# A change to a kernel

A Trainium2 kernel in raw Bass. Each change is traced through the code before it is run; then its result is given, and at the end why.

## The inputs

From the reference program:

~~~python
kernel_name = 'mk_recurrent_d2_jaxref_r8_34a7ce'
~~~

The reference program's inputs, by name, type and shape:

~~~text
L0_attn_x: float32 [4, 1024, 128]
L0_attn_k1: float32 [16, 128]
L0_attn_k2: float32 [16, 128]
L0_attn_k3: float32 [16, 128]
L0_attn_a1: float32 [16, 64, 1]
L0_attn_a2: float32 [16, 64, 1]
L0_attn_b1: float32 [16, 64, 1]
L0_attn_b2: float32 [16, 64, 1]
L0_attn_c: float32 [16, 64, 1]
L0_attn_value_weight: float32 [16, 128, 64]
L0_attn_output_weight: float32 [16, 128, 64]
L0_ffn_norm_w: float32 [128]
L0_ffn_w_macro: float32 [4, 128]
L0_ffn_w_micro: float32 [4, 2, 128]
L0_ffn_w1: float32 [8, 256, 128]
L0_ffn_w2: float32 [8, 128, 256]
L1_attn_rby: float32 [3]
L1_attn_Wq: float32 [128, 128]
L1_attn_bq: float32 [128]
L1_attn_Wk: float32 [128, 128]
L1_attn_bk: float32 [128]
L1_attn_Wv: float32 [128, 128]
L1_attn_bv: float32 [128]
L1_attn_Wo: float32 [128, 128]
L1_attn_bo: float32 [128]
L1_attn_ln_gamma: float32 [128]
L1_attn_ln_beta: float32 [128]
L1_ffn_wqkv: float32 [2, 128, 1536]
L1_ffn_q_scale: float32 [2, 64]
L1_ffn_k_scale: float32 [2, 64]
L1_ffn_wo: float32 [2, 512, 128]
L1_ffn_ln_g: float32 [2, 128]
L1_ffn_ln_b: float32 [2, 128]
L1_ffn_w1: float32 [2, 128, 682]
L1_ffn_b1: float32 [2, 682]
L1_ffn_w2: float32 [2, 341, 128]
L1_ffn_b2: float32 [2, 128]
~~~

## The kernel

This version passes the check below. Parts that the changes do not touch are left out, as marked.

~~~python
from contextlib import ExitStack
import numpy as np
import concourse.bass as bass
from concourse import mybir
from concourse.alu_op_type import AluOpType as ALU
ACT = mybir.ActivationFunctionType
F32 = mybir.dt.float32
BF16 = mybir.dt.bfloat16
I32 = mybir.dt.int32
AX = mybir.AxisListType.X
B, N, W = 4, 1024, 128
P = 128
T = N // P
HALF = 512
H0, A0 = 16, 64
NPOS = 64
HA = H0 * A0
CH = HA // P
E, F = 8, 256
NG, EPG = 4, 2
LOOPS = 2
FC = E * F // P
H1, DK = 16, 8
GH, NGRP = 4, 4
PARTS_W = 6
Q_STACK = (0, 0, 0, 1, 1, 2)
K_STACK = ((0, 3), (3, 2), (5, 1))
STACK = DK * 6
PIECES_M = 2
HALVES = 2 * NGRP
UNITS = HALVES * T
MPH = 32
AHEAD = MPH + 12
HL, DL, WIN = 8, 64, 64
INNER = HL * DL
HID = W * 4 * 2 // 3
DEPTH = 2
HC = [(c, min(P, HID - c)) for c in range(0, HID, P)]
KEYS = 2 * WIN
TWO_PI = 2.0 * np.pi
MAGIC = 1.5 * 2.0 ** 23
RSQRT_SEED = float(0x5F3759DF)
PM = 0.1 * float(np.sin(2.0 * np.pi * 0.25))
EPS_ADAPTIVE = 0.1 * float(np.sin(2.0 * np.pi * 0.5))
ENGINES = 4
def build(nc, d, out):
    with ExitStack() as ctx:
        def sb(name, shape, dt=F32):
            return ctx.enter_context(nc.sbuf_tensor(name, shape, dt))
        def sem(name):
            return ctx.enter_context(nc.semaphore(name))
        PS = ctx.enter_context(nc.psum_tensor("PS", [P, 8, HALF], F32))
        def pair(i):
            return PS[:, i:i + 2, :].rearrange("p a n -> p (a n)")
        res = {}
        for name, shape, dt in RESIDENT:
            res[name] = sb(name, [P] + list(shape), dt)
        ident, upper, last_row, ones = res["ident"], res["upper"], res["last_row"], res["ones"]
        shift, shift_in = res["shift"], res["shift_in"]
        identb = sb("identb", [P, P], BF16)
        band = sb("band", [P, 2, KEYS], BF16)
        p1 = sb("p1", [P, T, H0])
        p2e = sb("p2e", [P, T, H0])
        pe_tok = sb("pe_tok", [P, T, W])
        rot_c = sb("rot_c", [P, DEPTH, T, 2, DL])
        rot_s = sb("rot_s", [P, DEPTH, T, 2, DL])
        sc = sb("sc", [P, 16])
        cq, ofac, epsr = sc[:, 0:1], sc[:, 1:2], sc[:, 2:3]
        bqc = sc[:, 4:5]
        gam = sb("gam", [P, W])
        x_in = sb("x_in", [P, T, W])
        xf = sb("xf", [P, T, W])
        s_at = sb("s_at", [P, T, W])
        zz = sb("zz", [P, T, W])
        x1 = sb("x1", [P, T, W])
        xn2 = sb("xn2", [P, T, W])
        tmp = sb("tmp", [P, T, W])
        tmp2 = sb("tmp2", [P, T, W])
        xa, s1 = s_at, zz
        xn = xn2
        xT = sb("xT", [P, N])
        st6 = sb("st6", [P, T, 6])
        mv = sb("mv", [P, T, 2])
        var = sb("var", [P, T])
        nr_y = sb("nr_y", [P, T])
        nr_t = sb("nr_t", [P, T])
        nmr = sb("nmr", [P, T])
        arena = sb("arena", [P, 22528])
        used = [0]
        def take(shape, dt=F32, at=None):
            n = int(np.prod(shape))
            words = n if dt == F32 else (n + 1) // 2
            if at is None:
                at = used[0]
                used[0] += words
            assert at + words <= 22528, (shape, at, words)
            v = arena[:, at:at + words]
            if dt == BF16:
                v = v.bitcast(BF16)
            names = " ".join(f"d{i}" for i in range(len(shape)))
            return v.rearrange(f"p ({names}) -> p {names}", **{f"d{i}": s for i, s in enumerate(shape)})
        nrow = take([N])
        u_a = take([2, N])
        u_k = take([2, N])
        sinb = take([2, N])
        ang = take([T, W // 2])
        ang_k = take([T, W // 2])
        rot_src = take([T, 4, DL])
        p2s = take([T, H0])
        band_f = take([2, KEYS])
        one_f = take([2, N], BF16)
        used[0] = 0
        cl = take([T, 48])
        ex = take([T, 48])
        rsum = take([T, H0])
        alpha = take([T, H0])
        den0 = take([T, H0])
        Aw = take([T, H0])
        Bw = take([T, H0])
        cv = take([2, HA])
        csb = take([2, HA])
        ub = take([2, HA])
        o_all = take([T, HA])
        oT = take([2, CH, P])
        l0_end = used[0]
        used[0] = 0
        hs = take([8, HALF])
        ym = take([4, T // 2, W])
        used[0] = l0_end
        lr = take([T, 12])
        re = take([T, 12])
        rp = take([T, 12])
        rsm = take([T, 5])
        rinv = take([T, 5])
        cmp1 = take([T, NG, NG])
        cmp2 = take([T, NG, NG])
        rank = take([T, NG])
        selw = take([T, NG])
        sw = take([T])
        um = take([T, NG])
        ue = take([T, NG])
        first = take([T, NG])
        comb = take([T, NG, EPG])
        xr0, xr0T = xf, x1[:].rearrange("p t w -> p (t w)")
        used[0] = 0
        QS = take([NGRP, 2, N], BF16)
        KS = take([NGRP, 2, N], BF16)
        vaug = take([T, H1, 32])
        pb_at = used[0]
        pb = take([8, N])
        at = pb_at
        qkf = take([2, N], F32, at); at += 2 * N
        qkr = take([2, N], F32, at); at += 2 * N
        qk3 = take([2, 3, N], BF16, at)
        on = tmp[:].rearrange("p t w -> p (t w)")
        den_t = tmp2[:].rearrange("p t w -> p (t w)")
        o_t = xT[:]
        mxp = take([2, GH, T // 2, 2])
        mneg = take([2, MPH // 2])
        msp = take([2, PIECES_M, P], BF16)
        used[0] = 0
        kT = take([4, WIN + N])
        qT = take([4, N])
        vl = take([T, INNER])
        vz = take([T, INNER])
        ssq = take([T, 2 * HL])
        rq = take([T, 2 * HL])
        rqt = take([T, 2 * HL])
        ml = take([2, 2, 4])
        sl = take([3, 2, 4])
        rl = take([3, 2, 4])
        after = used[0]
        pl = take([3, 2, 4, KEYS])
        pt = take([2, 2, 4, P])
        olT = x_in[:].rearrange("p (q c) n -> p q c n", c=4)
        part = [take([2 * INNER], F32, after + i * 2 * INNER) for i in range(4)]
        hT = take([N], F32, after + 4 * 2 * INNER)
        flat = [v[:].rearrange("p t w -> p (t w)") for v in (tmp, x_in, s_at, tmp2)]
        qk_a = part[0:2] + flat[0:2]
        qk_b = flat[2:4]
        qk_sq = part[2:4]
        used[0] = 4 * (WIN + N)
        gl = take([2, N])
        hg = take([3, N])
        names = """out_gone xnT_ps xnT lg clipped ex rs den_ps ab v_ps cv u cum_ps csb t1 o oT_ps oT s_ps s
        xr xrT_ps xrT rt rt_read rt_in rt_ex up_ps hs y ym z g0 xn2
        xa xaT_ps xaT q_ps k_ps v1_ps qkf bf1 r1 bf2 bf3 vaug scr_w qs_loaded0 qs_loaded1 qs_loaded2 qs_loaded3 mx_ps mx mneg mT_ps msp m_scr m_row
        st_ps p pv on on_moved otn xab op_ps x2 s1
        sh_ps hsh hcp_v hT_ps hT hT_late qkv_ps sq rotb rqe qkr kq_ps kq vl s_lps ml p_exp pn ssq ssq_ok rq0 rot vz ptd pt_ps pt o_lps olT ol_ps xf
        ffn_tile g_ps a_ps gl hg y2_ps xb gfin obuf
        cleared dve_step act_step arrive""".split()
        l0_names = names[1:names.index("xn2")]
        S = {n: sem(n) for n in names}
        go, x_loaded, out_done, xn_tiles = sem("go"), sem("x_loaded"), sem("out_done"), sem("xn_tiles")
        S0 = {n: sem(n) for n in "w_loaded k_loaded one_set one_w dve0 act0 u_ready sn p_ps p_read2".split()}
        def stepper(eng, s):
            n = [0]
            def link(ins):
                n[0] += 1
                ins.then_inc(s, 1)
                eng.wait_ge(s, n[0])
            return link
        up_ring = []
        for k in range(2 * LOOPS):
            for e in range(E):
                if k in (1, 2) and e == 3:
                    up_ring.append(("xT", k + 1, 0))
                if k in (1, 2) and e == 4:
                    up_ring.append(("rt", k + 1, 0))
                for c in ((0, 1, 2, 3) if e == 0 else (2 * e + 2, 2 * e + 3) if e + 1 < E else ()):
                    up_ring.append(("up", k, c))
        up_at = {v: i for i, v in enumerate(up_ring)}
        def up_bank(kind, k, c):
            return up_at[kind, k, c] % 4
        ring = []
        for h in range(HALVES):
            for n in range(MPH):
                ring.append(("mx", h, n))
                if n == 1 and 2 <= h:
                    ring.append(("mT", h - 1, 0))
            if h == 0 or h == HALVES - 1:
                ring.append(("mT", h, 0))
        ring_at = {v: i for i, v in enumerate(ring)}
        def ring_bank(kind, h, n):
            return 5 + ring_at[kind, h, n] % 3
        def bc(v, shape, axis):
            return v.unsqueeze(axis).broadcast_to(shape)
        def meet(eng, b):
            eng.drain().then_inc(S["arrive"], 1)
            eng.wait_ge(go, b + 1)
        block = ctx.enter_context(nc.Block())
        @block.sync
        def _(sp):
            for name, _, _ in RESIDENT:
                sp.dma_start(res[name][:], d[name]).then_inc(S0["w_loaded"], 16)
            sp.dma_start(nrow, d["nrow"]).then_inc(S0["k_loaded"], 16)
            sp.dma_start(rot_src, d["rot_src"]).then_inc(S0["k_loaded"], 16)
            sp.dma_start(band_f, d["band"]).then_inc(S0["k_loaded"], 16)
            sp.wait_ge(S0["one_set"], 1)
            sp.dma_start(d["scr_1"], one_f[0:PIECES_M]).then_inc(S0["one_w"], 16)
            sp.wait_ge(S0["one_w"], 16)
            scr_q, scr_k, scr_m = d["scr_q"], d["scr_k"], d["scr_m"]
            sp.dma_start(x_in[:], d["x"][0].rearrange("(t p) w -> p t w", p=P)).then_inc(x_loaded, 16)
            sp.sem_inc(S["out_gone"], 1)
            with sp.Fori(0, B) as b:
                x_next = d["x"][bass.ds(b + 1, 1)].rearrange("a (t p) w -> p (a t) w", p=P)
                ob_ = out[bass.ds(b, 1)].rearrange("a (t p) w -> p (a t) w", p=P)
                for qk in range(2):
                    for i in range(3):
                        sp.wait_ge(S["bf%d" % (i + 1)], qk + 1)
                        sp.dma_start((scr_k if qk else scr_q)[:, i], qk3[:, qk, i, :]).then_inc(S["scr_w"], 16)
                sp.wait_ge(S["scr_w"], 16 * PARTS_W)
                def load_group(g):
                    for r in range(2):
                        heads_q = scr_q[GH * g:GH * g + GH].rearrange("(s r) i c n -> r i c s n", r=2)[r]
                        heads_k = scr_k[GH * g:GH * g + GH].rearrange("(s r) i c n -> r i c s n", r=2)[r]
                        for i, piece in enumerate(Q_STACK):
                            sp.dma_start(QS[64 * r + DK * i:64 * r + DK * i + DK, g], heads_q[piece])\
                                .then_inc(S["qs_loaded%d" % g], 16)
                        i = 0
                        for row, count in K_STACK:
# ... lines 262 to 267 left out
                def load_max(h):
                    g, hq = h // 2, h % 2
                    sp.wait_ge(S["msp"], h + 1)
                    if h >= 2:
                        sp.wait_ge(S["m_row"], 32 * h)
                    sp.dma_start(scr_m[h % 2].rearrange("i (r c) -> r i c", c=P), msp[0:MPH // 2, h % 2])\
                        .then_inc(S["m_scr"], 16)
                    sp.wait_ge(S["m_scr"], 16 * (h + 1))
                    rows = scr_m[h % 2].rearrange("i (s r n) -> r i s n", r=2, n=HALF)
                    for r in range(2):
                        sp.dma_start(QS[64 * r + STACK:64 * r + STACK + PIECES_M, g, :, HALF * hq:HALF * hq + HALF],
                                     rows[r]).then_inc(S["m_row"], 16)
                def move_out(g):
                    sp.wait_ge(S["on"], 2 * g + 2)
                    for j in range(GH):
                        h = GH * g + j
                        sp.dma_start(o_t[DK * h:DK * h + DK], on[32 * j:32 * j + DK]).then_inc(S["on_moved"], 16)
                        sp.dma_start(den_t[DK * h:DK * h + DK], on[32 * j + DK:32 * j + 2 * DK])\
                            .then_inc(S["on_moved"], 16)
# ... lines 287 to 351 left out
                    for t in range(T + 2):
                        u = l * T + t
                        if t < T:
                            v = qk_a[u % 4]
                            pool.wait_ge(S["rotb"], u + 1)
                            pool.tensor_tensor(v, v, qk_b[u % 2], ALU.add).then_inc(S["rot"], 1)
                        if t >= 2:
                            k = u - 2
                            pool.wait_ge(S["rot"], k + 1)
                            pool.wait_ge(S["rqe"], k + 1)
                            v = qk_a[k % 4][:, INNER:].rearrange("p (h c) -> p h c", c=DL)
                            pool.tensor_tensor(v, v, bc(rq[:, t - 2, HL:], [P, HL, DL], 2), ALU.mult)\
                                .then_inc(S["qkr"], 1)
                    if l == 0:
                        pool.wait_ge(S["x2"], T)
                        pool.tensor_tensor(s1[:], s1[:], bc(gam[:], [P, T, W], 1), ALU.mult).then_inc(S["s1"], 1)
                        pool.wait_ge(S["s1"], 1)
                        pool.tensor_tensor(s1[:], s1[:], bc(res["ln_beta"][:], [P, T, W], 1), ALU.add)\
                            .then_inc(S["s1"], 1)
                    pool.wait_ge(S["xf"], (2 * l + 1) * T)
                    pool.wait_ge(S["hT"], 4 * l + 4)
                    pool.tensor_tensor(tmp2[:], xf[:], bc(res["b2f"][:, l], [P, T, W], 1), ALU.add)\
                        .then_inc(S["xb"], 1)
                meet(pool, b)
        @block.scalar
        def _(act):
            act.wait_ge(S0["dve0"], 1)
            for i in range(2):
                for c in range(CH):
                    n = i * CH + c
                    act.wait_ge(S0["u_ready"], n + 1)
                    if n >= 2:
                        act.wait_ge(S0["p_ps"], n - 1)
                    act.activation(sinb[:, n % 2], u_a[:, n % 2], ACT.Sin, scale=6.283185).then_inc(S0["sn"], 1)
            act.wait_ge(S0["u_ready"], 2 * CH + 1)
            act.activation(pe_tok.rearrange("p t (f s) -> p t f s", s=2)[:, :, :, 0], ang, ACT.Sin)\
                .then_inc(S0["act0"], 1)
            act.activation(pe_tok.rearrange("p t (f s) -> p t f s", s=2)[:, :, :, 1], ang_k, ACT.Sin)\
                .then_inc(S0["act0"], 1)
            act.wait_ge(S0["p_read2"], 1)
            act.activation(p2e[:], p2s, ACT.Exp).then_inc(S0["act0"], 1)
            act.wait_ge(S0["act0"], 3)
            with act.Fori(0, B) as b:
                link = stepper(act, S["act_step"])
                for i in range(2):
                    act.wait_ge(S["xnT_ps"], 4 * i + 4)
                    act.copy(xT[:, i * HALF:i * HALF + HALF], PS[:, 6 + i, :]).then_inc(S["xnT"], 1)
                act.wait_ge(S["clipped"], 1)
                act.activation(ex, cl, ACT.Exp).then_inc(S["ex"], 1)
                for i in range(2):
                    act.wait_ge(S["xrT_ps"], 4 * i + 4)
                    act.activation(xr0T[:, i * HALF:i * HALF + HALF], PS[:, 6 + i, :], ACT.Identity,
                                   scale=res["norm_w"][:, 0:1]).then_inc(S["xrT"], 1)
                for t in range(T):
                    act.wait_ge(S["cum_ps"], t + 1)
                    if t >= 2:
                        act.wait_ge(S["t1"], t - 1)
                    act.copy(csb[:, t % 2], pair(4 + 2 * (t % 2))).then_inc(S["csb"], 1)
                    if t == 1:
                        act.wait_ge(S["rt_in"], 1)
                        act.activation(re, re, ACT.Exp).then_inc(S["rt_ex"], 1)
                for t in range(T):
                    act.wait_ge(S["oT_ps"], t + 1)
                    if t >= 2:
                        act.wait_ge(S["s_ps"], t - 1)
                    act.copy(oT[:, t % 2].rearrange("p c n -> p (c n)"), pair(2 * (t % 2))).then_inc(S["oT"], 1)
                    if t % 4 == 3:
                        act.wait_ge(S["s_ps"], t + 1)
                        act.copy(s_at[:, t - 3:t + 1].rearrange("p t w -> p (t w)"), PS[:, 4 + t // 4, :])\
                            .then_inc(S["s"], 4)
                for k in range(2 * LOOPS):
                    for e in range(E):
                        if k in (1, 2) and e == 3:
                            hf = (k + 1) % 2
                            act.wait_ge(S["xrT_ps"], 8 + 4 * k)
                            act.activation(xT[:, HALF * hf:HALF * hf + HALF], PS[:, up_bank("xT", k + 1, 0), :],
                                           ACT.Identity, scale=res["norm_w"][:, 0:1]).then_inc(S["xrT"], 1)
                        for c in ((0, 1, 2, 3) if e == 0 else (2 * e + 2, 2 * e + 3) if e + 1 < E else ()):
                            n = k * FC + c
                            act.wait_ge(S["up_ps"], n + 1)
                            if n >= 8:
                                act.wait_ge(S["y"], n // 2 - 3)
                            act.activation(hs[:, n % 8], PS[:, up_bank("up", k, c), :], ACT.Silu).then_inc(S["hs"], 1)
                        if k in (1, 2) and e == 5:
                            half = slice(T // 2 * ((k + 1) % 2), T // 2 * ((k + 1) % 2) + T // 2)
                            act.wait_ge(S["rt_in"], k + 1)
                            act.activation(re[:, half], re[:, half], ACT.Exp).then_inc(S["rt_ex"], 1)
                        if k == 3 and e == 3:
                            act.wait_ge(S["z"], 3 * E)
                            act.activation(tmp[:, 0:T // 2], zz[:, 0:T // 2], ACT.Silu).then_inc(S["g0"], 1)
                act.wait_ge(S["z"], 4 * E)
                act.activation(tmp[:, T // 2:T], zz[:, T // 2:T], ACT.Silu).then_inc(S["g0"], 1)
                for i in range(2):
                    act.wait_ge(S["xaT_ps"], 4 * i + 4)
                    act.copy(xT[:, i * HALF:i * HALF + HALF], PS[:, i, :]).then_inc(S["xaT"], 1)
                for qk in range(2):
                    act.wait_ge(S["q_ps" if qk == 0 else "k_ps"], 1)
                    if qk == 0:
                        act.activation(qkf[:, 0], pair(2), ACT.Identity, bias=bqc, scale=cq).then_inc(S["qkf"], 1)
                    else:
                        act.activation(qkf[:, 1], pair(4), ACT.Identity, bias=res["bk"][:, 0:1]).then_inc(S["qkf"], 1)
                for qk in range(2):
                    act.wait_ge(S["qkf"], qk + 1)
                    act.copy(qk3[:, qk, 0], qkf[:, qk]).then_inc(S["bf1"], 1)
                for qk in range(2):
                    act.wait_ge(S["r1"], qk + 1)
                    act.copy(qk3[:, qk, 1], qkr[:, qk]).then_inc(S["bf2"], 1)
                act.wait_ge(S["scr_w"], 16 * PARTS_W)
                for n in range(2 * UNITS + 3):
                    if n < 2 * UNITS:
                        act.wait_ge(S["st_ps"], n + 1)
                        if n >= 8:
                            act.wait_ge(S["pv"], n // 2 - 3)
                        act.activation(pb[:, n % 8], pair(2 * (n % 2)), ACT.Exp).then_inc(S["p"], 1)
                    if n >= 16 and n % 16 == 2:
                        h = n // 16 - 1
                        g, hq = h // 2, h % 2
                        act.wait_ge(S["pv"], T * (h + 1))
                        if g and hq == 0:
                            act.wait_ge(S["on_moved"], 128 * g)
                        act.copy(on[:, HALF * hq:HALF * hq + HALF], PS[:, 4, :]).then_inc(S["on"], 1)
                for l in range(DEPTH):
                    for i in range(2):
                        act.wait_ge(S["hT_ps"], 16 * l + 4 * i + 4)
                        act.copy(hT[0:64, i * HALF:i * HALF + HALF], PS[0:64, 1 + i, :]).then_inc(S["hT"], 1)
                    if l == 0:
                        act.wait_ge(S["cleared"], 3)
                    for t in range(T + 4):
                        u = l * T + t
                        if t >= 4:
                            k, tt = u - 4, t - 4
                            act.wait_ge(S["kq_ps"], 2 * k + 1)
                            act.copy(qT[:, :, P * tt:P * tt + P], PS[:, 6, :].rearrange("p (c n) -> p c n", c=4))\
                                .then_inc(S["kq"], 1)
                            act.wait_ge(S["kq_ps"], 2 * k + 2)
                            act.copy(kT[:, :, WIN + P * tt:WIN + P * tt + P],
                                     PS[:, 7, :].rearrange("p (c n) -> p c n", c=4)).then_inc(S["kq"], 1)
                        if t < T:
                            act.wait_ge(S["rotb"], u + 1)
                            if u >= 2:
                                act.wait_ge(S["ssq"], u - 1)
                            act.activation(qk_sq[u % 2], pair(2 * (t % 2)), ACT.Square).then_inc(S["sq"], 1)
                            act.copy(vl[:, t], PS[:, 4 + t % 2, :]).then_inc(S["vl"], 1)
                        if 2 <= t <= T and t % 2 == 0:
                            k = t - 2
                            act.wait_ge(S["ssq_ok"], u // 2)
                            act.activation(rqt[:, k:k + 2], ssq[:, k:k + 2], ACT.Sqrt).then_inc(S["rq0"], 1)
                    for u in range(T + 4):
                        n = T * l + u
                        if u < T:
                            act.wait_ge(S["ml"], n + 1)
                            if n >= 3:
                                act.wait_ge(S["pt_ps"], 2 * (n - 2))
                            for r in range(2):
                                for c in range(4):
                                    h = 2 * c + r
                                    act.activation(pl[:, n % 3, r, c], PS[:, 2 * (n % 2) + r, KEYS * c:KEYS * c + KEYS],
                                                   ACT.Exp, bias=ml[:, n % 2, r, c:c + 1], scale=rq[:, u, h:h + 1],
                                                   accum_out=sl[:, n % 3, r, c:c + 1]).then_inc(S["p_exp"], 1)
                        if 2 <= u <= T + 1:
                            m = n - 2
                            if m >= 2:
                                act.wait_ge(S["o_lps"], m - 1)
                            act.wait_ge(S["pt_ps"], 2 * m + 1)
                            act.copy(pt[:, m % 2, 0], PS[:, 4, :].rearrange("p (c n) -> p c n", c=4)).then_inc(S["pt"], 1)
                        if 3 <= u <= T + 2:
                            q = n - 3
                            act.wait_ge(S["o_lps"], q + 1)
                            if q >= 2:
                                act.wait_ge(S["ol_ps"], q - 1)
                            act.copy(olT[:, q % 2], PS[:, 6, :].rearrange("p (c n) -> p c n", c=4))\
                                .then_inc(S["olT"], 1)
                    for i in range(2):
                        act.wait_ge(S["hT_ps"], 16 * l + 8 + 4 * i + 4)
                        act.activation(xT[:, i * HALF:i * HALF + HALF], PS[:, 1 + i, :], ACT.Identity,
                                       bias=res["ln_b"][:, l:l + 1], scale=res["ln_g"][:, l:l + 1])\
                            .then_inc(S["hT"], 1)
                    for i, (c, m) in enumerate(HC):
                        n = l * 3 + i
                        act.wait_ge(S["g_ps"], n + 1)
                        if n >= 2:
                            act.wait_ge(S["hg"], n - 1)
                        act.activation(gl[0:m, n % 2], PS[0:m, 3:5, :].rearrange("p a n -> p (a n)"), ACT.Gelu,
                                       bias=res["b1g"][0:m, l * 3 + i:l * 3 + i + 1]).then_inc(S["gl"], 1)
                act.wait_ge(S["xf"], 2 * T * DEPTH)
                act.activation(tmp[:], xf[:], ACT.Silu).then_inc(S["gfin"], 1)
                meet(act, b)
        @block.vector
        def _(dve):
            dve.memset(one_f, 1.0).then_inc(S0["one_set"], 1)
            dve.memset(sc[:], 0.0).then_inc(S0["dve0"], 1)
            dve.wait_ge(S0["dve0"], 1)
            dve.wait_ge(S0["w_loaded"], 16 * len(RESIDENT))
            dve.wait_ge(S0["k_loaded"], 48)
            dve.wait_ge(S0["one_w"], 16)
            k0 = [1]
            def link(ins):
                k0[0] += 1
                ins.then_inc(S0["dve0"], 1)
                dve.wait_ge(S0["dve0"], k0[0])
            link(dve.tensor_copy(identb[:], ident[:]))
            link(dve.tensor_copy(band[:], band_f))
            pa = res["pos_ab"]
            link(dve.tensor_scalar(pa[:], pa[:], 1.0 / TWO_PI, None, ALU.mult))
            for i in range(2):
                for c in range(CH):
                    n = i * CH + c
                    if n >= 2:
                        dve.wait_ge(S0["sn"], n - 1)
                    a, o = pa[:, 2 * i, c:c + 1], pa[:, 2 * i + 1, c:c + 1]
                    link(dve.tensor_scalar(u_a[:, n % 2], nrow, a, o, ALU.mult, ALU.add))
                    link(dve.tensor_scalar(u_k[:, n % 2], u_a[:, n % 2], MAGIC, MAGIC, ALU.add, ALU.subtract))
                    dve.tensor_tensor(u_a[:, n % 2], u_a[:, n % 2], u_k[:, n % 2], ALU.subtract)\
                        .then_inc(S0["u_ready"], 1)
            rby = res["rby"]
            link(dve.tensor_scalar(sc[:, 5:6], rby[:, 2:3], PM, 1.0, ALU.mult, ALU.add))
            link(dve.tensor_scalar(res["pe_base"][:], res["pe_base"][:], sc[:, 5:6], None, ALU.mult))
            link(dve.reciprocal(res["pe_base"][:], res["pe_base"][:]))
            link(dve.tensor_tensor(ang, bc(res["pos"][:], [P, T, W // 2], 2), bc(res["pe_base"][:], [P, T, W // 2], 1),
                                   ALU.mult))
            link(dve.tensor_scalar(ang_k, ang, 1.0 / TWO_PI, MAGIC, ALU.mult, ALU.add))
            link(dve.tensor_scalar(ang_k, ang_k, MAGIC, None, ALU.subtract))
            link(dve.scalar_tensor_tensor(ang, ang_k, -6.28125, ang, ALU.mult, ALU.add))
            link(dve.scalar_tensor_tensor(ang, ang_k, -(TWO_PI - 6.28125), ang, ALU.mult, ALU.add))
            link(dve.tensor_scalar(ang, ang, 3.1415925, -3.1415925, ALU.min, ALU.max))
            link(dve.tensor_scalar(ang_k, ang, -1.0, None, ALU.mult))
            link(dve.tensor_tensor(ang_k, ang_k, ang, ALU.min))
            dve.tensor_scalar(ang_k, ang_k, float(np.pi / 2), None, ALU.add).then_inc(S0["u_ready"], 1)
            link(dve.tensor_scalar(sc[:, 6:7], rby[:, 0:1], 0.1, 1.0, ALU.mult, ALU.add))
            link(dve.tensor_scalar(sc[:, 7:8], rby[:, 1:2], 0.05, None, ALU.mult))
            link(dve.tensor_tensor(sc[:, 8:9], sc[:, 6:7], sc[:, 7:8], ALU.add))
            link(dve.tensor_scalar(sc[:, 9:10], rby[:, 2:3], 0.15, None, ALU.mult))
            link(dve.tensor_tensor(sc[:, 8:9], sc[:, 8:9], sc[:, 9:10], ALU.add))
            link(dve.tensor_scalar(cq, sc[:, 8:9], 1.0 / float(np.sqrt(DK)), None, ALU.mult))
            link(dve.tensor_scalar(bqc, res["bq"][:, 0:1], cq, None, ALU.mult))
            link(dve.tensor_scalar(ofac, rby[:, 2:3], EPS_ADAPTIVE, 1.0, ALU.mult, ALU.add))
            link(dve.tensor_scalar(epsr, rby[:, 1:2], 0.1, 1.0, ALU.mult, ALU.add))
            link(dve.tensor_scalar(epsr, epsr, 1e-5, None, ALU.mult))
            link(dve.tensor_scalar(sc[:, 10:11], rby[:, 2:3], 0.05, None, ALU.mult))
            link(dve.tensor_tensor(sc[:, 10:11], sc[:, 10:11], sc[:, 6:7], ALU.add))
            link(dve.tensor_scalar(gam[:], res["ln_gamma"][:], sc[:, 10:11], None, ALU.mult))
            for l in range(DEPTH):
                for qk in range(2):
                    if qk == 0:
                        link(dve.tensor_scalar(res["qk_scale"][:, l, 0], res["qk_scale"][:, l, 0], 8.0, None, ALU.mult))
                    link(dve.tensor_tensor(rot_c[:, l, :, qk], rot_src[:, :, 2 * qk],
                                           bc(res["qk_scale"][:, l, qk, 0], [P, T, DL], 1), ALU.mult))
                    link(dve.tensor_tensor(rot_s[:, l, :, qk], rot_src[:, :, 2 * qk + 1],
                                           bc(res["qk_scale"][:, l, qk, 1], [P, T, DL], 1), ALU.mult))
            dve.wait_ge(S0["p_ps"], 2 * CH)
            link(dve.tensor_copy(p1.rearrange("p t h -> p (t h)"), PS[:, 0, 0:T * H0]))
            dve.tensor_scalar(p2s.rearrange("p t h -> p (t h)"), PS[:, 1, 0:T * H0], 20.0, -20.0, ALU.min, ALU.max)\
                .then_inc(S0["p_read2"], 1)
            dve.wait_ge(S0["act0"], 3)
            def rsqrt(v, y, t_, steps=3):
                link(dve.tensor_scalar(t_.bitcast(I32), v.bitcast(I32), 1, None, ALU.logical_shift_right))
                link(dve.tensor_scalar(y.bitcast(I32), t_.bitcast(I32), -1.0, RSQRT_SEED, ALU.mult, ALU.add))
                for _ in range(steps):
                    link(dve.scalar_tensor_tensor(t_, y, -0.5, y, ALU.mult, ALU.mult))
                    link(dve.tensor_tensor(t_, t_, v, ALU.mult))
                    link(dve.scalar_tensor_tensor(y, t_, 1.5, y, ALU.add, ALU.mult))
            def norm_scales(src, eps, ts=range(T)):
                a = slice(ts[0], ts[-1] + 1)
                if src is not None:
                    for t in ts:
                        ins = dve.bn_stats(st6[:, t], src[:, t])
                    link(ins)
                for t in ts:
                    ins = dve.bn_aggr(mv[:, t], st6[:, t])
                link(ins)
                link(dve.tensor_scalar(var[:, a], mv[:, a, 1], eps, None, ALU.add))
                rsqrt(var[:, a], nr_y[:, a], nr_t[:, a])
                link(dve.scalar_tensor_tensor(nmr[:, a], mv[:, a, 0], -1.0, nr_y[:, a], ALU.mult, ALU.mult))
            def norm_apply(src, dst, done, ts=range(T)):
                for t in ts:
                    dve.tensor_scalar(dst[:, t], src[:, t], nr_y[:, t:t + 1], nmr[:, t:t + 1],
                                      ALU.mult, ALU.add).then_inc(done, 1)
            def layer_norm(src, dst, eps, done):
                norm_scales(src, eps)
                norm_apply(src, dst, S[done])
            dve.wait_ge(x_loaded, 16)
            norm_scales(x_in, 1e-5)
            norm_apply(x_in, xn, xn_tiles)
            with dve.Fori(0, B) as b:
                link = stepper(dve, S["dve_step"])
                def rms_scales(src, dst, ts):
                    a = slice(ts[0], ts[-1] + 1)
                    for t in ts:
                        ins = dve.tensor_tensor_reduce(dst[:, t], src[:, t], src[:, t], 1.0, 0.0, ALU.mult, ALU.add,
                                                       var[:, t:t + 1])
                    link(ins)
                    link(dve.tensor_scalar(var[:, a], var[:, a], 1.0 / W, 1e-6, ALU.mult, ALU.add))
                    rsqrt(var[:, a], nr_y[:, a], nr_t[:, a])
                def rms_apply(src, dst, ts):
                    for t in ts:
                        dve.tensor_scalar(dst[:, t], src[:, t], nr_y[:, t:t + 1], None, ALU.mult).then_inc(S["xr"], 1)
                def route_in(r, a, m_ps):
                    mac, mic = lr[:, a, 0:NG], lr[:, a, NG:12].rearrange("p t (g e) -> p t g e", e=EPG)
                    emac, emic = re[:, a, 0:NG], re[:, a, NG:12].rearrange("p t (g e) -> p t g e", e=EPG)
                    nt = a.stop - a.start
                    dve.wait_ge(S["rt"], r + 1)
                    dve.tensor_copy(lr[:, a].rearrange("p t c -> p (t c)"), m_ps).then_inc(S["rt_read"], 1)
                    dve.wait_ge(S["rt_read"], r + 1)
                    link(dve.tensor_reduce(rsm[:, a, 0], mac, AX, ALU.max))
                    link(dve.tensor_reduce(rsm[:, a, 1:5], mic, AX, ALU.max))
                    link(dve.tensor_tensor(emac, mac, bc(rsm[:, a, 0], [P, nt, NG], 2), ALU.subtract))
                    dve.tensor_tensor(emic, mic, bc(rsm[:, a, 1:5], [P, nt, NG, EPG], 3), ALU.subtract)\
                        .then_inc(S["rt_in"], 1)
                def route_out(r, a):
                    nt = a.stop - a.start
                    emac, emic = re[:, a, 0:NG], re[:, a, NG:12].rearrange("p t (g e) -> p t g e", e=EPG)
                    pmac, pmic = rp[:, a, 0:NG], rp[:, a, NG:12].rearrange("p t (g e) -> p t g e", e=EPG)
                    c1, c2, rk, sl_, sw_, um_, ue_ = cmp1[:, a], cmp2[:, a], rank[:, a], selw[:, a], sw[:, a], um[:, a], ue[:, a]
                    dve.wait_ge(S["rt_ex"], r + 1)
                    link(dve.tensor_reduce(rsm[:, a, 0], emac, AX, ALU.add))
                    link(dve.tensor_reduce(rsm[:, a, 1:5], emic, AX, ALU.add))
                    link(dve.reciprocal(rinv[:, a], rsm[:, a]))
                    link(dve.tensor_tensor(pmac, emac, bc(rinv[:, a, 0], [P, nt, NG], 2), ALU.mult))
                    link(dve.tensor_tensor(pmic, emic, bc(rinv[:, a, 1:5], [P, nt, NG, EPG], 3), ALU.mult))
                    sq4 = [P, nt, NG, NG]
                    link(dve.tensor_tensor(c1, bc(pmac, sq4, 2), bc(pmac, sq4, 3), ALU.is_gt))
                    link(dve.tensor_tensor(c2, bc(pmac, sq4, 2), bc(pmac, sq4, 3), ALU.is_equal))
                    link(dve.tensor_tensor(c2, c2, bc(res["before"][:], sq4, 1), ALU.mult))
                    link(dve.tensor_tensor(c1, c1, c2, ALU.add))
                    link(dve.tensor_reduce(rk, c1, AX, ALU.add))
                    link(dve.tensor_scalar(rk, rk, 2.0, None, ALU.is_lt))
                    link(dve.tensor_tensor(sl_, pmac, rk, ALU.mult))
                    link(dve.tensor_reduce(sw_, sl_, AX, ALU.add))
                    link(dve.tensor_scalar(sw_, sw_, 1e-9, None, ALU.add))
                    link(dve.reciprocal(sw_, sw_))
                    link(dve.tensor_tensor(sl_, sl_, bc(sw_, [P, nt, NG], 2), ALU.mult))
                    link(dve.tensor_reduce(um_, pmic, AX, ALU.max))
                    link(dve.tensor_scalar(ue_, um_, 1e-9, None, ALU.add))
                    link(dve.reciprocal(ue_, ue_))
                    link(dve.tensor_tensor(um_, um_, ue_, ALU.mult))
                    link(dve.tensor_tensor(sl_, sl_, um_, ALU.mult))
                    link(dve.tensor_tensor(first[:, a], pmic[:, :, :, 0], pmic[:, :, :, 1], ALU.is_ge))
                    link(dve.tensor_tensor(comb[:, a, :, 0], sl_, first[:, a], ALU.mult))
                    link(dve.tensor_tensor(comb[:, a, :, 1], sl_, comb[:, a, :, 0], ALU.subtract))
                dve.wait_ge(xn_tiles, b * T + T)
                rms_scales(xn, xr0, range(T))
                rms_apply(xn, xr0, range(T))
                dve.wait_ge(S["lg"], 1)
                lg = PS[:, 4, 0:T * 48].rearrange("p (t c) -> p t c", c=48)
                link(dve.tensor_tensor(cl[:, :, 0:16], lg[:, :, 0:16], p1[:], ALU.add))
                link(dve.tensor_scalar(cl[:, :, 16:48], lg[:, :, 16:48], 20.0, -20.0, ALU.min, ALU.max))
                dve.tensor_scalar(cl[:, :, 0:16], cl[:, :, 0:16], 20.0, -20.0, ALU.min, ALU.max)\
                    .then_inc(S["clipped"], 1)
                dve.wait_ge(S["ex"], 1)
                cross, diag, extra = ex[:, :, 0:16], ex[:, :, 16:32], ex[:, :, 32:48]
                link(dve.memset(rsum[:, 0], 0.0))
                for t in range(T - 1):
                    ins = dve.tensor_tensor(rsum[:, t + 1], rsum[:, t], cross[:, t], ALU.add)
                    if t < T - 2:
                        link(ins)
                ins.then_inc(S["rs"], 1)
                link(dve.tensor_tensor(alpha, p2e[:], extra, ALU.mult))
                dve.wait_ge(S["den_ps"], 1)
                link(dve.tensor_tensor(den0, PS[:, 5, 0:T * H0].rearrange("p (t h) -> p t h", h=H0), alpha, ALU.mult))
                link(dve.tensor_tensor(den0, den0, diag, ALU.add))
                link(dve.reciprocal(den0, den0))
                link(dve.tensor_tensor(Aw, alpha, den0, ALU.mult))
                dve.tensor_tensor(Bw, diag, den0, ALU.mult).then_inc(S["ab"], 1)
                dve.wait_ge(S["ab"], 1)
                route_in(0, slice(0, T), PS[:, 4, T * 48:T * 60])
                def heads(v):
                    return v.rearrange("p (h a) -> p h a", a=A0)
                full = [P, H0, A0]
                for t in range(T + 1):
                    if t < T:
                        dve.wait_ge(S["v_ps"], t + 1)
                        if t >= 2:
                            dve.wait_ge(S["cum_ps"], t - 1)
                            dve.wait_ge(S["o"], t - 1)
                        v_ps = heads(pair(2 * (t % 2)))
                        dve.tensor_tensor(heads(cv[:, t % 2]), v_ps, bc(cross[:, t], full, 2), ALU.mult)\
                            .then_inc(S["cv"], 1)
                        dve.tensor_tensor(heads(ub[:, t % 2]), v_ps, bc(Bw[:, t], full, 2), ALU.mult)\
                            .then_inc(S["u"], 1)
                    if t >= 1:
                        k = t - 1
                        dve.wait_ge(S["csb"], k + 1)
                        dve.tensor_tensor(heads(o_all[:, k]), heads(csb[:, k % 2]), bc(Aw[:, k], full, 2), ALU.mult)\
                            .then_inc(S["t1"], 1)
                        if k == 1:
                            route_out(0, slice(0, T))
                def last_z(k):
                    half = slice(T // 2 * (k % 2), T // 2 * (k % 2) + T // 2)
                    m = E * k + E - 1
                    dve.wait_ge(S["ym"], m + 1)
                    dve.wait_ge(S["z"], m)
                    dve.tensor_tensor(zz[:, half], zz[:, half], ym[:, m % 4], ALU.add).then_inc(S["z"], 1)
                def gate(hf):
                    half = slice(T // 2 * hf, T // 2 * hf + T // 2)
                    dve.wait_ge(S["g0"], hf + 1)
                    link(dve.tensor_tensor(tmp[:, half], tmp[:, half], s_at[:, half], ALU.mult))
                    link(dve.tensor_tensor(x1[:, half], x_in[:, half], tmp[:, half], ALU.add))
                    ts = range(T // 2 * hf, T // 2 * hf + T // 2)
                    norm_scales(x1, 1e-5, ts)
                    norm_apply(x1, xn2, S["xn2"], ts)
                for k in range(2 * LOOPS):
# ... lines 753 to 797 left out
                def max_rows(h):
                    rows = slice(0, MPH // 2)
                    dve.wait_ge(S["mT_ps"], h + 1)
                    if h >= 2:
                        dve.wait_ge(S["m_scr"], 16 * (h - 1))
                    m_ps = PS[rows, ring_bank("mT", h, 0), 0:P]
                    link(dve.tensor_copy(msp[rows, h % 2, 0], m_ps))
                    dve.tensor_tensor(msp[rows, h % 2, 1], m_ps, msp[rows, h % 2, 0], ALU.subtract)\
                        .then_inc(S["msp"], 1)
# ... lines 807 to 822 left out
                def shifted_half(l):
                    dve.memset(hT[64:P, 0:1], 0.0).then_inc(S["hT_late"], 1)
                    for i in range(2):
                        dve.wait_ge(S["hT_ps"], 16 * l + 4 * i + 4)
                        n = HALF - i
                        dve.tensor_copy(hT[64:P, HALF * i + 1:HALF * i + 1 + n], PS[64:P, 1 + i, 0:n])\
                            .then_inc(S["hT_late"], 1)
# ... lines 830 to 880 left out
                    def own_half(t):
                        dve.wait_ge(S["xf"], 2 * T * l + t + 1)
                        dve.tensor_copy(tmp[:, t, 0:64], xf[:, t, 0:64]).then_inc(S["hcp_v"], 1)
                    def late_stats(t):
                        if t < T - 1:
                            dve.wait_ge(S["hsh"], 32 * (l * (T - 1) + t + 1))
                            dve.wait_ge(S["hcp_v"], (T + 1) * l + t + 1)
                        else:
                            dve.wait_ge(S["hcp_v"], (T + 1) * (l + 1))
                        return dve.bn_stats(st6[:, t], tmp[:, t])
# ... lines 891 to 956 left out
            def mm(o, w, v, start=True, stop=True, **kw):
                return pe.matmul(o, w, v, start=start, stop=stop, **kw)
# ... lines 959 to 968 left out
            def transposes(src, bank, ready, done, base=0):
                for t in range(T):
                    if ready:
                        pe.wait_ge(S[ready], base + t + 1)
                    pe.transpose(PS[:, bank + t // 4, P * (t % 4):P * (t % 4) + P], src[:, t], ident[:])\
                        .then_inc(S[done], 1)
# ... lines 975 to 982 left out
                def values(t):
                    if t >= 2:
                        pe.wait_ge(S["u"], t - 1)
                    for hf in range(2):
                        ins = mm(PS[:, 2 * (t % 2) + hf, :], xT[:, P * t:P * t + P],
                                 res["vw"][:, HALF * hf:HALF * hf + HALF])
                    ins.then_inc(S["v_ps"], 1)
# ... lines 990 to 1016 left out
                def out_transposes(t):
                    pe.wait_ge(S["o"], t + 1)
                    if t == 1:
                        pe.wait_ge(S["u"], T)
                    if t >= 2:
                        pe.wait_ge(S["oT"], t - 1)
                    for c in range(CH):
                        ins = pe.transpose(PS[:, 2 * (t % 2) + c // 4, P * (c % 4):P * (c % 4) + P],
                                           o_all[:, t, P * c:P * c + P], ident[:])
                    ins.then_inc(S["oT_ps"], 1)
# ... lines 1027 to 1036 left out
                def up_free(i):
                    if i >= 4:
                        kind, k, c = up_ring[i - 4]
                        if kind == "up":
                            pe.wait_ge(S["hs"], FC * k + c + 1)
                        elif kind == "xT":
                            pe.wait_ge(S["xrT"], k + 1)
                        else:
                            pe.wait_ge(S["rt_read"], k)
                def up(k, c):
                    hf = k % 2
                    up_free(up_at["up", k, c])
                    src = xr0T if k < 2 else xT
                    mm(PS[:, up_bank("up", k, c), :], res["w1e"][:, P * c:P * c + P],
                       src[:, HALF * hf:HALF * hf + HALF]).then_inc(S["up_ps"], 1)
# ... lines 1052 to 1101 left out
                def ring_free(i):
                    if i >= 3:
                        kind, h, n = ring[i - 3]
                        if kind == "mx":
                            pe.wait_ge(S["mx"], MPH * h + n + 1)
                        else:
                            pe.wait_ge(S["msp"], h + 1)
# ... lines 1109 to 1161 left out
                def out_products():
                    pe.wait_ge(S["otn"], 1)
                    for t in range(T):
                        ins = mm(PS[:, 6 + t // 4, W * (t % 4):W * (t % 4) + W], o_t[:, P * t:P * t + P], res["wo1"][:])
                    ins.then_inc(S["op_ps"], 1)
# ... lines 1167 to 1177 left out
                    def qkv(t):
                        u = l * T + t
                        if t >= 2:
                            pe.wait_ge(S["vl"], u - 1)
                        w = res["wqkv"][:, l]
                        for i, bank in enumerate((2 * (t % 2), 2 * (t % 2) + 1, 4 + t % 2)):
                            ins = mm(PS[:, bank, :], hT[:, P * t:P * t + P], w[:, HALF * i:HALF * i + HALF])
                        ins.then_inc(S["qkv_ps"], 1)
                    def kq(t):
                        u = l * T + t
                        for i in range(2):
                            pe.wait_ge(S["qkr" if i else "rot"], u + 1)
                            if u:
                                pe.wait_ge(S["kq"], 2 * u - 1 + i)
                            for c in range(4):
                                ins = pe.transpose(PS[:, 6 + i, P * c:P * c + P],
                                                   qk_a[u % 4][:, HALF * i + P * c:HALF * i + P * c + P], ident[:])
                            ins.then_inc(S["kq_ps"], 1)
# ... lines 1196 to 1270 left out
                    def second(k):
                        pe.wait_ge(S["hg"], 3 * l + k + 1)
                        c, m = HC[k]
                        for t in range(T):
                            ins = mm(PS[:, 7 if t < 4 else 0, W * (t % 4):W * (t % 4) + W], hg[0:m, k, P * t:P * t + P],
                                     res["wf2"][0:m, l, k], start=(k == 0 and t % 4 == 0), stop=(k == 2),
                                     skip_group_check=True)
                            if k == 2 and t % 4 == 3:
                                ins.then_inc(S["y2_ps"], 1)
# ... lines 1280 to 1292 left out
RESIDENT = [
# ... lines 1294 to 1342 left out
    def rows(v):
        return np.broadcast_to(np.asarray(v)[None], (P,) + np.asarray(v).shape).copy()
    def chunks(v, n):
        return np.ascontiguousarray(v.reshape((n, P) + v.shape[1:]).swapaxes(0, 1))
# ... lines 1347 to 1384 left out
def kernel(**inputs):
# ... lines 1386 to 1389 left out
    for name, v in {**constants(), **layouts(inputs)}.items():
        arrays[f"in_{name}"] = v
        d[name] = nc.dram_tensor(f"in_{name}", v.shape, mybir.dt.from_np(v.dtype), kind="ExternalInput").ap()
    d["scr_q"] = nc.dram_tensor("scr_q", (H1, 3, DK, N), BF16, kind="Internal").ap()
    d["scr_k"] = nc.dram_tensor("scr_k", (H1, 3, DK, N), BF16, kind="Internal").ap()
    d["scr_m"] = nc.dram_tensor("scr_m", (2, PIECES_M, GH * HALF), BF16, kind="Internal").ap()
    d["scr_1"] = nc.dram_tensor("scr_1", (PIECES_M, 2 * N), BF16, kind="Internal").ap()
    out = nc.dram_tensor("out_x", (B, N, W), F32, kind="ExternalOutput").ap()
# ... lines 1398 to 1401 left out
~~~

## The check

Each version is built for the chip and then run in the instruction-level simulator with its race detector on. The run must end, and the outputs must be finite and agree with the reference within bounds. A version can fail by a data race, a semaphore race, a deadlock, NaN or inf, wrong values, a read of memory that it has not written, or a refusal by the build. The simulator fills memory that was never written with NaN and refuses most reads of bytes that still belong to an earlier tile.

## Change 1, to the kernel above

~~~diff
--- before.py
+++ after.py
@@ -549,6 +549,7 @@
                 k0[0] += 1
                 ins.then_inc(S0["dve0"], 1)
                 dve.wait_ge(S0["dve0"], k0[0])
+            link(dve.tensor_tensor_scan(u_a[:,0], u_a[:,1], u_a[:,1], 0.0, ALU.add, ALU.add))
             link(dve.tensor_copy(identb[:], ident[:]))
             link(dve.tensor_copy(band[:], band_f))
             pa = res["pos_ab"]
~~~

### Trace

1. The diff has one hunk. In the vector block, just after the setup `link` is defined and before `link(dve.tensor_copy(identb[:], ident[:]))`, it adds `link(dve.tensor_tensor_scan(u_a[:,0], u_a[:,1], u_a[:,1], 0.0, ALU.add, ALU.add))`. It writes `u_a[:,0]`, reads `u_a[:,1]` twice, and increments `S0["dve0"]` once, followed by a wait.

2. Shapes and addresses. `nrow = take([N])` covers arena words 0 to 1023. `u_a = take([2, N])` covers 1024 to 3071, so `u_a[:,0]` is words 1024 to 2047 and `u_a[:,1]` is 2048 to 3071. Each operand is [128, 1024] F32 in SBUF, starting at partition 0. Output and inputs do not overlap. Both inputs start in the same quadrant, so the Trainium skill's held/hang rule for two SBUF inputs in different quadrants does not apply. SBUF does not grow.

3. Semaphore count. `dve.memset(sc[:], 0.0).then_inc(S0["dve0"], 1)` brings the count to 1, and `k0 = [1]`. The added link makes `k0[0]` 2, increments to 2 and waits for 2. The identb copy then takes 3, the band copy 4, the `pa` scaling 5, and so on. Every later target is computed from `k0`, so all move together. Is there an outside waiter with a fixed value? The scalar block has `act.wait_ge(S0["dve0"], 1)`, met by the memset alone, before and after the change. Further increments do not make that wait ambiguous, because the first increment is the memset's and the queue waits on it. The count closes.

4. Who writes `u_a[:,1]` before this instruction? The preceding vector lines are `dve.memset(one_f, 1.0)` and `dve.memset(sc[:], 0.0)`, followed by waits for `w_loaded`, `k_loaded` 48 and `one_w` 16. The three k loads target `nrow`, `rot_src` and `band_f`. None is `u_a`.

5. Could another take at the same address fill words 2048 to 3071? In the setup layout, `nrow` 0-1023, `u_a` 1024-3071, `u_k` 3072-5119, `sinb` 5120-7167, `ang` 512 words 7168-7679, `ang_k` 7680-8191, `rot_src` 8 * 4 * 64 = 2048 words 8192-10239, `p2s` 128 words 10240-10367, `band_f` 512 words 10368-10879, and `one_f` in BF16 1024 words 10880-11903. None of those loads or memsets reaches 2048-3071. Other views such as `cl`, `QS` and `kT` do alias it, but they are written inside the `Fori` loop, after setup.

6. Could another engine fill it during setup? The scalar setup writes `sinb`, `pe_tok` and `p2e`, and starts after `u_ready`, which the vector engine raises later. The sync queue's printed setup writes resident tensors, the three constants, `scr_1` and `x_in`. Some Pool and PE setup lines are left out, so a write there is not visible; nothing printed has the vector queue wait for one.

7. When does `u_a[:,1]` first get a value? The loop `for i in range(2): for c in range(CH)` has CH = 1024/128 = 8. At n = 0 `link(dve.tensor_scalar(u_a[:, n % 2], nrow, a, o, ...))` writes `u_a[:,0]`; at n = 1 it writes `u_a[:,1]`. Both come after the added line. The vector queue holds at each `link` wait, so the scan completes before n = 1 executes. The scan therefore reads 4096 bytes per partition that were never written, which the check names as a failure.

8. Does the output matter? `u_a[:,0]` is rewritten in full at n = 0, 1024 elements from `nrow`, before the `u_k` and scalar reads. So the scan's result never reaches an output; values alone would not be damaged. The scan's own read, however, meets the NaN that fills unwritten memory. The question is whether this counts as NaN or as an unwritten read. The source of the fault is a read of memory with no writer, and the check states such a read as a failure of its own; a NaN would be its consequence.

9. Race on the new accesses: `u_a[:,0]` has no earlier accessor, and the following n = 0 write sits behind the link's wait. Operand legality: a Vector scan over SBUF F32 with immediate 0.0 and add/add shows no conflict with the Trainium skill's rules; its compiler refusal concerns differing start partitions, and these agree.

10. Weighing: the semaphores and ordering close, and the result is dead. The one certain fault, on every schedule of the printed lines, is the read of `u_a[:,1]` before its first write at n = 1. The forecast is a failure by an uninitialised read, with a NaN report the nearest alternative.

Verdict before the run: it reads memory that it has not written, or goes out of bounds (chance of passing: 4 in 100).

### Result

The version read memory that it had not written, or went out of bounds.

~~~text
RuntimeError: Attempt to read data for sbuf tensor arena (id: 69) accessed memory that's uninitialized
~~~

## Trying a fix

Step 7 found this fault: the uninitialized read in `arena` is the added scan reading `u_a[:,1]`, words 2048 to 3071, before n = 1 first writes them. The repair must give those words a value earlier; a linked memset directly before the scan does so and keeps its operands.

~~~diff
--- before.py
+++ after.py
@@ -550,4 +550,5 @@
                 ins.then_inc(S0["dve0"], 1)
                 dve.wait_ge(S0["dve0"], k0[0])
+            link(dve.memset(u_a[:, 1], 0.0))
             link(dve.tensor_tensor_scan(u_a[:,0], u_a[:,1], u_a[:,1], 0.0, ALU.add, ALU.add))
             link(dve.tensor_copy(identb[:], ident[:]))
~~~

The memset covers all 1024 words of both scan inputs, and its `link` wait orders it before the scan. The scan writes zeros, which n = 0 overwrites. One more `dve0` increment moves every later `k0` target alike, and the scalar wait for 1 still follows the first memset. No space is added. The remaining risk is a left-out line that uses these words or `dve0` during setup; that is unlikely. Chance of passing: 94 in 100.

The patched version passed the check.

The pass confirms that the linked memset gives the scan's inputs a value in time; it does not show how the patched version behaves on a chip, where it was not run. The patch cures the fault that the check reports, keeps the scan and gives up nothing of the change; since the scan's result is overwritten, it changes no output. One detail of the forecast is loosely put: the scalar wait is met by the memset of `sc`, the first to increment `dve0`, and not by the first memset of the block, that of `one_f`, which increments `one_set`.

## Why change 1 failed

An operand that a vector instruction such as this scan reads needs a writer ahead of that read even where the instruction's result is dead; the rule comes from the check's text and the message. Before the change, each trip wrote its half of `u_a` before reading it, which protected these lines.

On a chip the scan would sum whatever SBUF held into `u_a[:,0]`, and trip n = 0 overwrites all 1024 elements of it before any reader. The outputs would therefore not be harmed; only the checker objects (not run on a chip).

The trace in hindsight. Steps 4 and 7 decided it, and both hold. Step 5 is false in two details. `band_f` has 2 * 128 = 256 words, not 512, so it ends at 10623, and `one_f` covers 10624 to 11647. `cl = take([T, 48])` covers words 0 to 383 and does not alias `u_a[:,1]`; `QS` (words 0 to 4095) and `kT` (words 0 to 4351) do. Its conclusion stands.

Step 6 rested partly on left-out Pool and PE setup lines; the failing run settles that none filled all the bytes in time. It also settles step 8's doubt: the simulator reported the uninitialized read rather than a NaN. The pass of the patched version, which keeps the scan, bears out steps 3 and 9 on the count and on the legality of the operands as far as the check tests them.

To carry over. When an instruction is added, find the writes that first fill the bytes its operands read and check that they come earlier and are ordered before the new read, even if the added result is later overwritten.
